# A change to a kernel

A Trainium2 kernel in raw Bass. Each change is traced through the code before it is run; then its result is given, and at the end why.

## The inputs

From the reference program:

~~~python
kernel_name = 'mk_conv_seq_d2_conv_nhwc512_r4_3c9ce2'
~~~

The reference program's inputs, by name, type and shape:

~~~text
x: float32 [4, 32, 32, 128]
L0_conv_attn_mask: float32 [16, 64, 64]
L0_conv_norm1_g: float32 [128]
L0_conv_norm1_b: float32 [128]
L0_conv_qkv_w: float32 [384, 128]
L0_conv_qkv_b: float32 [384]
L0_conv_proj_w: float32 [128, 128]
L0_conv_proj_b: float32 [128]
L0_conv_norm2_g: float32 [128]
L0_conv_norm2_b: float32 [128]
L0_conv_fc1_w: float32 [1024, 128]
L0_conv_fc1_b: float32 [1024]
L0_conv_fc2_w: float32 [128, 512]
L0_conv_fc2_b: float32 [128]
L1_conv_Wq: float32 [128, 16]
L1_conv_bq: float32 [16]
L1_conv_Wk: float32 [128, 16]
L1_conv_bk: float32 [16]
L1_conv_Wv: float32 [128, 128]
L1_conv_bv: float32 [128]
L1_conv_gamma: float32 [1]
~~~

## The kernel

This version passes the check below. Parts that the changes do not touch are left out, as marked.

~~~python
from contextlib import ExitStack
import concourse.bass as bass
import numpy as np
from concourse import mybir
F32 = mybir.dt.float32
F16 = mybir.dt.float16
BF16 = mybir.dt.bfloat16
ALU = mybir.AluOpType
ACT = mybir.ActivationFunctionType
AX = mybir.AxisListType
B, H, W, DIM = 4, 32, 32, 128
WIN, SHIFT = 8, 4
HEADS, HD = 16, 8
NWIN = (H // WIN) * (W // WIN)
WTOK = WIN * WIN
PAIRS = NWIN * B // 2
TOK = B * H * W
CHUNK = 512
CHUNKS = TOK // CHUNK
TPC = CHUNK // 128
# ... lines 21 to 23 left out
NB = H * W
# ... lines 25 to 28 left out
ROWS = 32
HP = HEADS // 2
MAXROW = 3 * HD
def at(start, size):
    return bass.ds(start, size)
def build(nc, t):
    ctx = ExitStack()
    with ctx:
        def sb(name, shape, dt=F32):
            return ctx.enter_context(nc.sbuf_tensor(name, shape, dt))
        def sem(name):
            return ctx.enter_context(nc.semaphore(name))
        qkv_w = sb("qkv_w", [128, 3 * DIM])
        qkv_b = sb("qkv_b", [33, 3 * DIM])
        g1b1 = sb("g1b1", [128, 4])
        w_scaled = sb("w_scaled", [128, 2 * HIDDEN])
        qkv_w16 = sb("qkv_w16", [128, 2, 3 * DIM], F16)
        qkv_b16 = sb("qkv_b16", [33, 3 * DIM], F16)
        sel33 = sb("sel33", [33, 128], F16)
        rope = sb("rope", [128, 2, 2, HD])
        ident = sb("ident", [128, 128])
        ident16 = sb("ident16", [128, 128], F16)
        identb = sb("identb", [128, 128], BF16)
        proj_w = sb("proj_w", [64, 2, DIM])
        proj_b = sb("proj_b", [128, DIM])
        fc1_w = sb("fc1_w", [128, 2 * HIDDEN])
        fc1_w16 = sb("fc1_w16", [128, 2, 2 * HIDDEN], F16)
        fc1_b = sb("fc1_b", [128, 2 * HBLK])
        fc1_bias = sb("fc1_bias", [128, 2 * HBLK])
        fc2_w = sb("fc2_w", [128, HBLK, DIM])
        fc2_ws = sb("fc2_ws", [128, HBLK, DIM])
        cols = sb("cols", [128, 4])
        fg_w = sb("fg_w", [128, 2, 64])
        fg_b = sb("fg_b", [64, 4])
        wv = sb("wv", [128, DIM])
        ln_const = sb("ln_const", [128, 3, TPC])
# ... lines 65 to 78 stand in the diff
        prep_dve = sem("prep_dve")
        prep_pe = sem("prep_pe")
        prep_pool = sem("prep_pool")
        ln_stats = sem("ln_stats")
        ln_pool = sem("ln_pool")
        ln_rstd = sem("ln_rstd")
        ln_norm = sem("ln_norm")
        ln_hi = sem("ln_hi")
# ... lines 87 to 93 stand in the diff
        r_done = sem("r_done")
        hi_done = sem("hi_done")
        lo_done = sem("lo_done")
# ... lines 97 to 99 left out
        s_done = sem("s_done")
# ... lines 101 to 103 left out
        t2_done = sem("t2_done")
        q2_ready = sem("q2_ready")
        st_done = sem("st_done")
# ... lines 107 to 109 left out
        pv_done = sem("pv_done")
        rec_done = sem("rec_done")
        norm_done = sem("norm_done")
        def wait(eng, s, value):
            if not isinstance(value, int) or value > 0:
                eng.wait_ge(s, value)
        N_LOADS = 20
        with ExitStack() as st:
            def tmp(name, shape, dt=F32):
                return st.enter_context(nc.sbuf_tensor(name, shape, dt))
# ... lines 120 to 129 left out
            with nc.Block() as block:
                @block.sync
                def _(sp):
                    for c in range(CHUNKS):
                        sp.dma_start(x_all[:, TPC * c:TPC * c + TPC, :],
                                     t["x"][:, TPC * c:TPC * c + TPC, :]).then_inc(x_loaded[c], 16)
                        if c == 0:
                            for dst, name in ((qkv_w, "qkv_w"), (qkv_b, "qkv_b"), (g1b1, "g1b1"), (ident16, "ident16"),
                                              (ident, "ident"), (sel33, "sel33")):
                                sp.dma_start(dst[:], t[name]).then_inc(loaded, 16)
                    for dst, name in ((rope, "rope"), (mask_f, "mask"), (identb, "identb"), (proj_w, "proj_w"),
                                      (proj_b, "proj_b"), (fc1_w, "fc1_w"), (fc1_b, "fc1_b"), (fc2_w, "fc2_w"),
                                      (cols, "cols"), (fg_w, "fg_w"), (fg_b, "fg_b"), (wv, "wv"), (ln_const, "ln_const"),
# ... lines 143 to 145 left out
                def _(dve):
                    def norm(c):
# ... lines 148 to 151 left out
                        for k in range(TPC):
                            last = dve.tensor_scalar(xn[:, c % 2, 128 * k:128 * k + 128], x_all[:, TPC * c + k, :],
                                                     rstd[:, c % 2, k:k + 1], nmr[:, c % 2, k:k + 1], ALU.mult, ALU.add)
# ... lines 155 to 161 stand in the diff
                            dve.wait_ge(x_loaded[c], 16)
                            if c >= 2:
                                dve.wait_ge(ln_rstd, c - 1)
# ... lines 165 to 171 left out
                        if 1 <= c <= CHUNKS:
# ... lines 173 to 176 left out
                    dve.tensor_scalar(w_scaled[:, 0:3 * DIM], qkv_w[:], g1b1[:, 0:1], WSCALE, ALU.mult, ALU.mult)\
                        .then_inc(prep_dve, 1)
                    dve.wait_ge(prep_dve, 1)
                    dve.tensor_copy(qkv_w16[:, 0, :], w_scaled[:, 0:3 * DIM]).then_inc(prep_dve, 1)
                    dve.wait_ge(prep_dve, 2)
                    dve.tensor_tensor(qkv_w16[:, 1, :], w_scaled[:, 0:3 * DIM], qkv_w16[:, 0, :], ALU.subtract)\
                        .then_inc(prep_dve, 1)
                    dve.wait_ge(prep_pe, 1)
                    dve.wait_ge(prep_dve, 3)
                    dve.tensor_tensor(w_scaled[0:33, 0:3 * DIM], ps[0:33, 2, 0:3 * DIM], qkv_b[:], ALU.add)\
                        .then_inc(prep_dve, 1)
                    dve.wait_ge(prep_dve, 4)
                    dve.tensor_scalar(qkv_b16[:], w_scaled[0:33, 0:3 * DIM], WSCALE, None, ALU.mult)\
                        .then_inc(prep_dve, 1)
                    dve.wait_ge(prep_dve, 5)
                    dve.scalar_tensor_tensor(out=qkv_b16[32:33, :], in0=w_scaled[32:33, 0:3 * DIM], scalar=WSCALE,
                                             in1=qkv_b16[32:33, :], op0=ALU.mult, op1=ALU.subtract)\
                        .then_inc(prep_dve, 1)
                    dve.wait_ge(prep_dve, 6)
                    dve.tensor_scalar(w_scaled[:], fc1_w[:], g1b1[:, 2:3], WSCALE, ALU.mult, ALU.mult)\
                        .then_inc(prep_dve, 1)
                    dve.wait_ge(prep_dve, 7)
                    dve.tensor_copy(fc1_w16[:, 0, :], w_scaled[:]).then_inc(prep_dve, 1)
                    dve.wait_ge(prep_dve, 8)
                    dve.tensor_tensor(fc1_w16[:, 1, :], w_scaled[:], fc1_w16[:, 0, :], ALU.subtract)\
                        .then_inc(prep_dve, 1)
                    dve.wait_ge(prep_pe, 2)
                    dve.tensor_tensor(fc1_bias[:], ps[:, 3, 0:2 * HBLK], fc1_b[:], ALU.add).then_inc(prep_dve, 1)
                    dve.wait_ge(prep_dve, 10)
                    dve.tensor_scalar(fc1_bias[:, 0:HBLK], fc1_bias[:, 0:HBLK], WSCALE, None, ALU.mult)\
                        .then_inc(prep_dve, 1)
                    dve.tensor_scalar(fc2_ws[:], fc2_w[:], 1.0 / WSCALE, None, ALU.mult).then_inc(prep_dve, 1)
                    m = mask_f[:]
                    dve.tensor_copy(mask16[:, 0], m).then_inc(prep_dve, 1)
                    dve.wait_ge(prep_dve, 13)
                    dve.tensor_tensor(mrest[:], m, mask16[:, 0], ALU.subtract).then_inc(prep_dve, 1)
                    dve.wait_ge(prep_dve, 14)
# ... lines 214 to 222 stand in the diff
                    for c in range(CHUNKS):
                        pool.wait_ge(ln_stats, 2 * c + 2)
                        if c >= 2:
# ... lines 226 to 235 left out
                            .then_inc(ln_rstd, 1)
                        pool.wait_ge(ln_hi, c + 1)
                        if c >= 2:
# ... lines 239 to 248 stand in the diff
                    for e in range(2):
                        pool.memset(v_hi[64 * e:64 * e + 64, :, :, e, :, HD:HD + 1], WSCALE).then_inc(prep_pool, 1)
                @block.scalar
                def _(act):
                    for c in range(CHUNKS):
# ... lines 254 to 259 left out
                def _(pe):
                    pe.wait_ge(loaded, 16 * N_LOADS)
                    for c in range(CHUNKS):
# ... lines 263 to 272 stand in the diff
                    for k in range(2 * HBLK):
                        last = pe.matmul(ps[:, 3, k:k + 1], fc1_w[:, 128 * k:128 * k + 128], g1b1[:, 3:4],
                                         start=True, stop=True)
                    last.then_inc(prep_pe, 1)
        with ExitStack() as st:
            def tmp(name, shape, dt=F32):
                return st.enter_context(nc.sbuf_tensor(name, shape, dt))
            ta = tmp("ta", [128, 2, 2, HEADS, HD])
            tb = tmp("tb", [128, 2, 2, HEADS, HD])
            rot = tmp("rot", [128, 2, 2, HEADS, HD])
            q_rows = tmp("q_rows", [128, 2, HEADS, ROWS], F16)
            k_rows = tmp("k_rows", [128, 2, HEADS, ROWS], F16)
            q_t = tmp("q_t", [128, 2, 4, 128], F16)
            k_t = tmp("k_t", [128, 2, 4, 4, 128], F16)
            q_t2 = tmp("q_t2", [128, 2, 4, 128], F16)
            mx = tmp("mx", [128, 2, HEADS])
            e_buf = tmp("e_buf", [128, 2, HEADS, WTOK])
            p_hi = tmp("p_hi", [128, 2, HEADS, WTOK], F16)
            p_lo = tmp("p_lo", [128, 2, HEADS, WTOK], F16)
            rec = tmp("rec", [128, 2, HP, 2])
# ... lines 293 to 298 stand in the diff
            FIRST, LAST = -2, PAIRS + 2
            LOOP_FROM, LOOP_TO = 4, PAIRS - 2
            def steps(eng, body):
                for n in range(FIRST, LOOP_FROM):
                    body(n, n // 2, n % 2)
                with eng.Fori(LOOP_FROM // 2, LOOP_TO // 2) as it:
                    for u in range(2):
                        body(it * 2 + u, it, u)
                for n in range(LOOP_TO, LAST + 1):
                    body(n, n // 2, n % 2)
            def valid(n, lag):
                return not isinstance(n, int) or 0 <= n - lag < PAIRS
            def turned_keys(copy, u, groups):
                for j in groups:
                    rows = slice(ROWS * j, ROWS * j + ROWS)
                    last = copy(k_t[rows, u, j], t1_ps[rows, 1])
                return last
            with nc.Block() as block:
# ... lines 317 to 364 stand in the diff
                        def keys(par):
# ... lines 366 to 382 stand in the diff
                            wait(pe, ka_ready, n + 1)
# ... lines 384 to 404 stand in the diff
                    dve.memset(q_rows[:], 0.0).then_inc(rows_set, 1)
                    dve.memset(k_rows[:], 0.0).then_inc(rows_set, 1)
                    dve.wait_ge(rows_set, 3)
                    dve.memset(k_rows[:, :, :, MAXROW:MAXROW + 2], MSCALE).then_inc(rows_set, 1)
# ... lines 409 to 415 stand in the diff
                                last = dve.tensor_tensor(dst[:, u], x,
                                                         rope[:, k].unsqueeze(2).broadcast_to([128, 2, HEADS, HD]), ALU.mult)
                            last.then_inc(rope_done, 1)
                        if valid(n, 0):
                            dve.wait_ge(s_done, n + 1)
                            dve.tensor_reduce(mx[:, u, :], ps[:, S_BANK:S_BANK + 2, :].rearrange("p b (h k) -> p (b h) k", h=8),
                                              AX.X, ALU.max).then_inc(max_done, 1)
                            dve.wait_ge(max_done, n + 1)
                            hi = q_rows[:, u, :, MAXROW]
                            lo = q_rows[:, u, :, MAXROW + 1]
                            dve.tensor_scalar(hi, mx[:, u, :], -1.0 / MSCALE, None, ALU.mult).then_inc(mhi_done, 1)
# ... lines 427 to 441 stand in the diff
                            turned_keys(dve.tensor_copy, v, (0, 1))
                            dve.tensor_copy(q_t[:, v], t1_ps[:, 0]).then_inc(qk_ready, 1)
                        if valid(n, 3):
                            i = n - 3
                            dve.wait_ge(pv_done, n - 2)
                            for r in range(2):
                                rows = slice(64 * r, 64 * r + 64)
                                last = dve.reciprocal(rec[rows, v], pv_ps[rows, :, :, r, HD])
                            last.then_inc(rec_done, 1)
                            dve.wait_ge(rec_done, n - 2)
                            for r in range(2):
                                rows = slice(64 * r, 64 * r + 64)
                                last = dve.tensor_tensor(
                                    a_all[rows, at(i, 1)].rearrange("p a e h d -> p h (a e) d"),
                                    pv_ps[rows, :, :, r, 0:HD],
                                    rec[rows, v].unsqueeze(3).broadcast_to([64, HP, 2, HD]), ALU.mult)
                            last.then_inc(norm_done, 1)
                    steps(dve, body)
                @block.scalar
                def _(act):
                    act.wait_ge(rows_set, 4)
                    act.wait_ge(prep_pool, 5)
                    def copy(out, in_):
# ... lines 465 to 477 stand in the diff
                            act.activation(e_buf[:, v], ps[:, ST_BANK:ST_BANK + 2, :].rearrange("p b (h q) -> p (b h) q", h=8),
                                           ACT.Exp).then_inc(exp_done, 1)
                        if valid(n, -1):
                            act.wait_ge(qk_ready, n + 2)
                            turned_keys(copy, v, (2, 3)).then_inc(ka_ready, 1)
# ... lines 483 to 488 stand in the diff
                                 rot[:, u, 0].unsqueeze(2).broadcast_to([128, HEADS, 2, HD]))
                            copy(k_rows[:, u].rearrange("p h (r d) -> p h r d", d=HD)[:, :, 0:3:2, :],
                                 rot[:, u, 1].unsqueeze(2).broadcast_to([128, HEADS, 2, HD])).then_inc(hi_done, 1)
                        if valid(n, 1):
                            act.wait_ge(exp_done, n)
                            wait(act, pv_done, n - 2)
                            copy(p_hi[:, v], e_buf[:, v]).then_inc(phi_done, 1)
                    steps(act, body)
                @block.gpsimd
                def _(pool):
                    pool.wait_ge(rows_set, 4)
                    def body(n, it, u):
                        v = 1 - u
                        if valid(n, -1):
                            pool.wait_ge(hi_done, n + 2)
                            pool.tensor_tensor(q_rows[:, v, :, 16:24], rot[:, v, 0], q_rows[:, v, :, 0:8], ALU.subtract)
                            pool.memset(q_rows[:, v, :, MAXROW:MAXROW + 2], 0.0)
                            pool.tensor_tensor(k_rows[:, v, :, 8:16], rot[:, v, 1], k_rows[:, v, :, 0:8], ALU.subtract)\
                                .then_inc(lo_done, 1)
                        if valid(n, -2):
                            pool.wait_ge(rope_done, n + 3)
                            wait(pool, hi_done, n + 1)
                            pool.tensor_tensor(
                                rot[:, u].rearrange("p a h (s d) -> p (a h) s d", s=2),
                                ta[:, u].rearrange("p a h (s d) -> p (a h) s d", s=2),
                                tb[:, u].rearrange("p a h (s d) -> p (a h) s d", s=2)[:, :, ::-1, :], ALU.add)\
                                .then_inc(r_done, 1)
                        if valid(n, 2):
                            pool.wait_ge(phi_done, n - 1)
                            pool.tensor_tensor(p_lo[:, u], e_buf[:, u], p_hi[:, u], ALU.subtract).then_inc(plo_done, 1)
# ... lines 519 to 543 left out
        with ExitStack() as st:
            def tmp(name, shape, dt=F32):
                return st.enter_context(nc.sbuf_tensor(name, shape, dt))
# ... lines 547 to 563 left out
            def steps(eng, body):
                body(0, 0, True, False)
                body(1, 1, True, True)
                with eng.Fori(1, CHUNKS // 2) as it:
                    for u in range(2):
                        body(it * 2 + u, u, True, True)
                body(CHUNKS, 0, False, True)
            with nc.Block() as block:
                @block.gpsimd
                def _(pool):
                    pool.wait_ge(norm_done, PAIRS)
                    def body(c, u, front, back):
                        if not front:
                            return
                        wait(pool, a_turned, c - 1)
                        pool.tensor_copy(a_s[:, u].rearrange("p t e d -> p (t e d)"),
                                         a_all[:, at(c * TPC, TPC)].rearrange("p t e h d -> p (t e h d)"))\
                            .then_inc(a_ready, 1)
                        wait(pool, x1_ready, c - 1)
                        pool.tensor_tensor(xb[:, u], x_all[:, at(c * TPC, TPC)],
                                           proj_b[:].unsqueeze(1).broadcast_to([128, TPC, DIM]), ALU.add).then_inc(xb_ready, 1)
                        pool.wait_ge(l2_stats, c * 2 + 2)
                        wait(pool, l2_norm, c - 1)
                        pool.tensor_tensor(veps[:, u, :], mv[:, u, :, 1], ln_const[:, 1, :], ALU.add).then_inc(l2_pool, 1)
                        pool.tensor_tensor(nmean[:, u, :], mv[:, u, :, 0], ln_const[:, 2, :], ALU.mult).then_inc(l2_pool, 1)
                        pool.wait_ge(l2_pool, c * 3 + 2)
                        pool.tensor_tensor(rstd[:, u, :], veps[:, u, :], ln_const[:, 0, :], ALU.pow).then_inc(l2_pool, 1)
                        pool.wait_ge(l2_pool, c * 3 + 3)
                        pool.tensor_tensor(nmr[:, u, :], nmean[:, u, :], rstd[:, u, :], ALU.mult).then_inc(l2_rstd, 1)
                        pool.wait_ge(l2_hi, c + 1)
                        wait(pool, l2_turned, c - 1)
                        pool.tensor_tensor(yl[:, u, :], yn[:, u, :], yh[:, u, :], ALU.subtract).then_inc(l2_lo, 1)
                    steps(pool, body)
                @block.tensor
                def _(pe):
                    pe.wait_ge(norm_done, PAIRS)
# ... lines 600 to 604 left out
                    def fc2(c, k):
                        pe.wait_ge(h_done, c * HBLK + k + 1)
                        pe.matmul(ps[:, 7, :], fc2_ws[:, k, :], hid[:, k % 2, :], start=(k == 0), stop=False,
                                  skip_group_check=True).then_inc(h_used, 1)
                    def body(c, u, front, back):
                        if front:
                            pe.wait_ge(a_ready, c + 1)
                            wait(pe, at_act, c)
                            wait(pe, at_dve, c)
                            for k in range(2 * TPC):
                                last = pe.matmul(ps[0:64, k // 4, 128 * (k % 4):128 * (k % 4) + 128],
                                                 a_s[:, u, k // 2, k % 2, :], ident[:], start=(k % 4 == 0), stop=True,
                                                 skip_group_check=True)
                            last.then_inc(a_turned, 1)
                        if back:
                            b = c - 1
                            v = 1 - u
                            for k in range(HBLK):
                                if k == 0:
                                    pe.wait_ge(l2_ready, b + 1)
                                wait(pe, silu_done, b * HBLK + (k - 1) if not isinstance(b, int) or b * HBLK + k > 1 else 0)
                                fc1(b, v, HBLK + k, 3 + 2 * (k % 2), gate_done)
                                wait(pe, h_done, b * HBLK + (k - 1) if not isinstance(b, int) or b * HBLK + k > 1 else 0)
                                fc1(b, v, k, 4 + 2 * (k % 2), up_done)
                                if k == 1:
                                    wait(pe, x2_done, b)
                                if k >= 1:
                                    fc2(b, k - 1)
                        if front:
                            pe.wait_ge(at_act, c + 1)
                            pe.wait_ge(at_dve, c + 1)
                            wait(pe, l2_ready, c)
                            for k in range(TPC):
                                for r in range(2):
                                    last = pe.matmul(ps[:, 2, 128 * k:128 * k + 128],
                                                     a_t[:, u, r, 2 * k:2 * k + 2, :],
                                                     proj_w[:, r, :], start=(k == 0 and r == 0), stop=(r == 1),
                                                     skip_group_check=True)
# ... lines 643 to 660 left out
                def _(dve):
                    def body(c, u, front, back):
                        if front:
                            dve.wait_ge(a_turned, c + 1)
                            wait(dve, prj_done, c - 1)
# ... lines 666 to 677 left out
                        if front:
                            dve.wait_ge(prj_done, c + 1)
                            dve.wait_ge(xb_ready, c + 1)
                            wait(dve, mlp_done, c - 1)
# ... lines 682 to 684 left out
                            wait(dve, l2_rstd, c - 1)
# ... lines 686 to 694 left out
                            wait(dve, l2_lo, c - 1)
# ... lines 696 to 704 left out
                def _(act):
                    def body(c, u, front, back):
                        if front:
                            act.wait_ge(a_turned, c + 1)
                            wait(act, prj_done, c - 1)
                            act.activation(a_t[:, u, :, TPC:2 * TPC, :],
                                           ps[0:64, 1, :].rearrange("p (k r q) -> p r k q", r=2, q=64), ACT.Copy).then_inc(at_act, 1)
                        if back:
                            b = c - 1
                            for k in range(HBLK):
                                act.wait_ge(gate_done, b * HBLK + k + 1)
                                if k >= 2 or not isinstance(b, int) or b > 0:
                                    act.wait_ge(h_done, b * HBLK + k - 1)
                                act.activation(sg[:, k % 2, :], ps[:, 3 + 2 * (k % 2), :], ACT.Silu,
                                               bias=fc1_bias[:, HBLK + k:HBLK + k + 1], scale=1.0 / WSCALE)\
                                    .then_inc(silu_done, 1)
                        if front:
                            act.wait_ge(l2_norm, c + 1)
                            wait(act, l2_turned, c - 1)
                            act.activation(yh[:, u, :], yn[:, u, :], ACT.Copy).then_inc(l2_hi, 1)
                        if back:
                            b = c - 1
                            act.wait_ge(mlp_done, b + 1)
                            act.activation(x2_all[:, :, at(b * 2, 2), :],
                                           ps[:, 7, :].rearrange("p (w b q) -> p b w q", w=2, b=B),
                                           ACT.Identity, bias=cols[:, 0:1], scale=1.0).then_inc(x2_done, 1)
                    steps(act, body)
        xs_ready = sem("xs_ready")
        fg_done = sem("fg_done")
# ... lines 734 to 740 stand in the diff
        mt_done = sem("mt_done")
        mrow_tmp = sem("mrow_tmp")
        mrow_ready = sem("mrow_ready")
# ... lines 744 to 754 left out
        with ExitStack() as st:
            def tmp(name, shape, dt=F32):
                return st.enter_context(nc.sbuf_tensor(name, shape, dt))
            xs = tmp("xs", [128, NB])
            fg = tmp("fg", [64, 2, NB])
            fgh = tmp("fgh", [64, 2, NB], F16)
            f_rows = tmp("f_rows", [128, NB], F16)
            g_rows = tmp("g_rows", [128, NB], F16)
            val = tmp("val", [128, BT, DIM])
# ... lines 764 to 774 left out
            with nc.Block() as block:
                @block.gpsimd
                def _(pool):
# ... lines 778 to 783 left out
                    pool.wait_ge(x2_done, CHUNKS)
                    pool.sem_inc(o_ready, 1)
                    def body(b, it, u):
                        pool.wait_ge(o_ready, b + 1)
                        pool.tensor_copy(xs[:], x2_all[:, at(b, 1)].rearrange("p a w q -> p (a w q)")).then_inc(xs_ready, 1)
                        for k in range(1, BT):
                            pool.wait_ge(exp4_done, b * BT + k + 1)
                            a = e4[:, 0, :] if False else None
                            pool.wait_ge(sum_done, b * BT + k)
                            pool.tensor_tensor(acc[:, k % 2, :], acc[:, (k + 1) % 2, :], e4[:, k % 3, :], ALU.add)\
                                .then_inc(sum_done, 1)
                    batches(pool, body)
                @block.tensor
                def _(pe):
                    pe.wait_ge(pads_set, 4)
                    def body(b, it, u):
                        pe.wait_ge(xs_ready, b + 1)
                        for k in range(2):
                            for n in range(2):
                                last = pe.matmul(ps[0:64, 2 * k + n, :], fg_w[:, k, :], xs[:, 512 * n:512 * n + 512],
                                                 start=True, stop=True)
                            last.then_inc(fg_done, 1)
                        for n in range(BT):
# ... lines 807 to 813 stand in the diff
                            if n >= 2:
                                pe.wait_ge(max4_done, b * BT + n - 1)
# ... lines 816 to 820 left out
                        for n in range(BT):
                            last = pe.matmul(ps[64:128, n // 4, 128 * (n % 4):128 * (n % 4) + 128],
                                             mx[:, n:n + 1].broadcast_to([128, 64]), ident[:], start=(n % 4 == 0),
                                             stop=True, skip_group_check=True)
# ... lines 825 to 849 left out
                def _(dve):
                    def body(b, it, u):
# ... lines 852 to 857 left out
                        for n in range(BT):
                            dve.wait_ge(s4_done, b * BT + n + 1)
                            dve.tensor_reduce(mx[:, n:n + 1],
                                              ps[:, 4 + 2 * (n % 2):6 + 2 * (n % 2), :].rearrange("p a b -> p (a b)"),
                                              AX.X, ALU.max).then_inc(max4_done, 1)
# ... lines 863 to 868 left out
                        dve.scalar_tensor_tensor(out=f_rows[96:97, :], in0=m96, scalar=-1.0 / MSCALE,
                                                 in1=mtmp[96:97, :], op0=ALU.mult, op1=ALU.subtract)\
# ... lines 871 to 880 left out
                        dve.tensor_scalar(rden[:], o4[:], cols[:, 2:3], cols[:, 1:2], ALU.add, ALU.mult)\
                            .then_inc(scaled_done, 1)
                        dve.wait_ge(scaled_done, b * 2 + 2)
                        dve.wait_ge(stored[u], it * 16 + 16)
                        dve.tensor_tensor(ob[:, u, :], rden[:], xs[:], ALU.add).then_inc(o_ready, 1)
                    batches(dve, body)
                @block.scalar
                def _(act):
                    def body(b, it, u):
                        for k in range(2):
# ... lines 891 to 897 stand in the diff
                            act.wait_ge(st4_done, b * BT + m + 1)
                            if m >= 3:
                                act.wait_ge(pv4_done, b * BT + m - 2)
                                act.wait_ge(sum_done, b * BT + m - 2)
                            act.activation(e4[:, m % 3, :], ps[:, 4 + 2 * (m % 2):6 + 2 * (m % 2), :]
                                           .rearrange("p a b -> p (a b)"), ACT.Exp).then_inc(exp4_done, 1)
                    batches(act, body)
                @block.sync
                def _(sp):
                    for u in range(2):
                        sp.sem_inc(stored[u], 16)
                    def body(b, it, u):
                        sp.wait_ge(o_ready, b + 2)
                        sp.dma_start(t["out"][at(b, 1)].rearrange("a p n -> (a p) n"), ob[:, u, :]).then_inc(stored[u], 16)
                    batches(sp, body)
                    for u in range(2):
                        sp.wait_ge(stored[u], 16 * (B // 2 + 1))
def _rope_tables():
    d1 = HD // 4
# ... lines 917 to 919 left out
    rows = np.broadcast_to(ang[:, None, :], (WIN, WIN, d1)).reshape(WTOK, d1)
    cols = np.broadcast_to(ang[None, :, :], (WIN, WIN, d1)).reshape(WTOK, d1)
# ... lines 922 to 926 left out
    both = np.stack([table * HD ** -0.5, table], 2)
    both = np.concatenate([both, both], 1)
# ... lines 929 to 945 left out
    both = np.stack([mask.transpose(1, 0, 2), mask.transpose(2, 0, 1)], 1)
# ... lines 947 to 986 left out
~~~

## The check

Each version is built for the chip and then run in the instruction-level simulator with its race detector on. The run must end, and the outputs must be finite and agree with the reference within bounds. A version can fail by a data race, a semaphore race, a deadlock, NaN or inf, wrong values, a read of memory that it has not written, or a refusal by the build. The simulator fills memory that was never written with NaN and refuses most reads of bytes that still belong to an earlier tile.

## Change 1, to the kernel above

~~~diff
--- before.py
+++ after.py
@@ -65,14 +65,14 @@
         ones = sb("ones", [128, 128])
         mask_f = sb("mask_f", [128, 2, NWIN, WTOK])
         mask16 = sb("mask16", [128, 3, 2, NWIN, WTOK], BF16)
-        mask_max = sb("mask_max", [128, 2, NWIN])
-        mask_any = sb("mask_any", [128, 2, NWIN])
+        mask_max = sb("mask_max", [128, 1])
+        mask_any = sb("mask_any", [128, 1])
         x_all = sb("x_all", [128, PAIRS, DIM])
         a_all = sb("a_all", [128, PAIRS, 2, HP, HD])
         until_mlp = ExitStack()
-        xn_all = until_mlp.enter_context(nc.sbuf_tensor("xn_all", [128, CHUNKS, 2, TPC, 128], F16))
-        v_hi = until_mlp.enter_context(nc.sbuf_tensor("v_hi", [128, PAIRS, HP, 2, 2, HD + 1], F16))
-        v_lo = until_mlp.enter_context(nc.sbuf_tensor("v_lo", [128, PAIRS, HP, 2, 2, HD + 1], F16))
+        xn_all = until_mlp.enter_context(nc.sbuf_tensor("xn_all", [128, PAIRS, 2, 128], F16))
+        v_hi = until_mlp.enter_context(nc.sbuf_tensor("v_hi", [128, 2, HP, 2, 2, HD + 1], F16))
+        v_lo = until_mlp.enter_context(nc.sbuf_tensor("v_lo", [128, 2, HP, 2, 2, HD + 1], F16))
         ps = ctx.enter_context(nc.psum_tensor("ps", [128, 8, 512], F32))
         loaded = sem("loaded")
         x_loaded = [sem(f"x_loaded{c}") for c in range(CHUNKS)]
@@ -87,7 +87,8 @@
         ln_lo = sem("ln_lo")
         ln_turned = sem("ln_turned")
         ln_ready = sem("ln_ready")
-        qkv_done = sem("qkv_done")
+        qk_done = sem("qk_done")
+        v_done = sem("v_done")
         rope_done = sem("rope_done")
         vhi_done = sem("vhi_done")
         vlo_done = sem("vlo_done")
@@ -155,7 +156,7 @@
                         last.then_inc(ln_norm, 1)
                     def ready(c):
                         dve.wait_ge(ln_turned, c + 1)
-                        dve.tensor_copy(xn_all[:, c].rearrange("p s t q -> p (s t q)"),
+                        dve.tensor_copy(xn_all[:, TPC * c:TPC * c + TPC].rearrange("p t s q -> p (t s q)"),
                                         ps[:, c % 2, :].bitcast(F16)).then_inc(ln_ready, 1)
                     for c in range(CHUNKS + 2):
                         if c < CHUNKS:
@@ -214,9 +215,9 @@
                     dve.tensor_copy(mask16[:, 1], mrest[:]).then_inc(prep_dve, 1)
                     dve.wait_ge(prep_dve, 15)
                     dve.tensor_tensor(mask16[:, 2], mrest[:], mask16[:, 1], ALU.subtract).then_inc(prep_dve, 1)
-                    for part in range(2):
-                        dve.tensor_reduce(mask_max[:, part, :], mask16[:, part, 0], AX.X, ALU.max,
-                                          apply_absolute_value=True).then_inc(prep_dve, 1)
+                    dve.wait_ge(prep_dve, 16)
+                    dve.tensor_reduce(mask_max[:], mask16[:, 1, 0].rearrange("p w k -> p (w k)"), AX.X, ALU.max,
+                                      apply_absolute_value=True).then_inc(prep_dve, 1)
                 @block.gpsimd
                 def _(pool):
                     pool.wait_ge(loaded, 16 * N_LOADS)
@@ -239,10 +240,9 @@
                             pool.wait_ge(ln_turned, c - 1)
                         pool.tensor_tensor(xl[:, c % 2, :], xn[:, c % 2, :], xh[:, c % 2, :], ALU.subtract)\
                             .then_inc(ln_lo, 1)
-                    pool.wait_ge(prep_dve, 18)
-                    pool.partition_all_reduce(mask_any[:].rearrange("p a w -> p (a w)"),
-                                              mask_max[:].rearrange("p a w -> p (a w)"), 128,
-                                              bass.bass_isa.ReduceOp.max).then_inc(prep_pool, 1)
+                    pool.wait_ge(prep_dve, 17)
+                    pool.partition_all_reduce(mask_any[:], mask_max[:], 128, bass.bass_isa.ReduceOp.max)\
+                        .then_inc(prep_pool, 1)
                     pool.memset(v_hi[:], 0.0).then_inc(prep_pool, 1)
                     pool.memset(v_lo[:], 0.0).then_inc(prep_pool, 1)
                     pool.wait_ge(prep_pool, 3)
@@ -263,10 +263,10 @@
                         pe.wait_ge(ln_lo, c + 1)
                         if c >= 2:
                             pe.wait_ge(ln_ready, c - 1)
-                        out = ps[:, c % 2, :].bitcast(F16).rearrange("p (s t q) -> p s t q", s=2, t=TPC)
+                        out = ps[:, c % 2, :].bitcast(F16).rearrange("p (t s q) -> p t s q", s=2, t=TPC)
                         for s, src in enumerate((xh, xl)):
                             for k in range(TPC):
-                                last = pe.transpose(out[:, s, k, :], src[:, c % 2, 128 * k:128 * k + 128], ident16[:])
+                                last = pe.transpose(out[:, k, s, :], src[:, c % 2, 128 * k:128 * k + 128], ident16[:])
                         last.then_inc(ln_turned, 1)
                     pe.matmul(ps[0:33, 2, 0:3 * DIM], g1b1[:, 1:2].broadcast_to([128, 33]), qkv_w[:], start=True,
                               stop=True).then_inc(prep_pe, 1)
@@ -293,6 +293,7 @@
             rows_set = st.enter_context(nc.semaphore("rows_set"))
             S_BANK, ST_BANK, QKV_BANK, T1_BANK, T2_BANK, PV_BANK = 0, 2, 4, 5, 6, 7
             qkv_ps = ps[:, QKV_BANK, :]
+            v_ps = ps[:, T2_BANK, 256:256 + DIM]
             t1_ps = ps[:, T1_BANK, :].bitcast(F16).rearrange("p (a c q) -> p a c q", a=2, c=4)
             t2_ps = ps[:, T2_BANK, 0:256].bitcast(F16).rearrange("p (c q) -> p c q", c=4)
             pv_ps = ps[:, PV_BANK, 0:HP * 4 * (HD + 1)].rearrange("p (h e r d) -> p h e r d", h=HP, e=2, r=2)
@@ -317,48 +318,33 @@
                 @block.tensor
                 def _(pe):
                     pe.wait_ge(ln_ready, CHUNKS)
-                    pe.wait_ge(prep_dve, 18)
+                    pe.wait_ge(prep_dve, 17)
                     pe.wait_ge(prep_pool, 5)
                     pe.wait_ge(rows_set, 4)
-                    def tokens(i, s):
-                        if isinstance(i, int):
-                            return xn_all[:, i // TPC, s, i % TPC, :]
-                        return xn_flat[:, at((i // TPC) * (2 * CHUNK) + (i % TPC) * 128 + s * CHUNK, 128)]
-                    xn_flat = xn_all[:].rearrange("p c s t q -> p (c s t q)")
-                    def project(i):
+                    def project(out, i, cols):
                         for n, (xs, ws) in enumerate(((0, 0), (0, 1), (1, 0))):
-                            pe.matmul(qkv_ps[:, 0:3 * DIM], tokens(i, xs), qkv_w16[:, ws, :], start=(n == 0), stop=False)
-                        pe.matmul(qkv_ps[:, 0:3 * DIM], sel33[:], qkv_b16[:], start=False, stop=True)\
-                            .then_inc(qkv_done, 1)
-                    def add_mask(bank, w, side, part):
-                        for b in range(2):
-                            mm = mask16[:, part, side, at(w, 1), :].broadcast_to([128, 8, WTOK])
-                            pe.matmul(ps[:, bank + b, :].rearrange("p (h k) -> p h k", h=8), identb[:], mm,
-                                      start=False, stop=False, skip_group_check=True)
-                    def any_part(part, w):
-                        return pe.value_load(mask_any[0:1, part, at(w, 1)].bitcast(mybir.dt.int32))
-                    def scores(bank, left, right, w, side):
-                        def heads(hs):
-                            for h in hs:
-                                for e in range(2):
-                                    last = pe.matmul(
-                                        ps[64 * e:64 * e + 64, bank + h // 8, WTOK * (h % 8):WTOK * (h % 8) + WTOK],
-                                        left(h, e), right(h, e), start=(h % 8 == 0), stop=(h >= HEADS - 2),
-                                        skip_group_check=True)
-                            return last
-                        heads(range(HEADS - 2))
-                        with pe.If(any_part(0, w) > 0):
-                            add_mask(bank, w, side, 0)
-                            with pe.If(any_part(1, w) > 0):
-                                add_mask(bank, w, side, 1)
-                                add_mask(bank, w, side, 2)
-                        return heads(range(HEADS - 2, HEADS))
+                            pe.matmul(out, xn_all[:, at(i, 1), xs, :].rearrange("p a q -> p (a q)"),
+                                      qkv_w16[:, ws, cols], start=(n == 0), stop=False, skip_group_check=True)
+                        return pe.matmul(out, sel33[:], qkv_b16[:, cols], start=False, stop=True,
+                                         skip_group_check=True)
+                    def scores(bank, left, right, w, side, parts):
+                        for part in range(parts):
+                            for b in range(2):
+                                mm = mask16[:, part, side, at(w, 1), :].broadcast_to([128, 8, WTOK])
+                                pe.matmul(ps[:, bank + b, :].rearrange("p (h k) -> p h k", h=8), identb[:], mm,
+                                          start=(part == 0), stop=False, skip_group_check=True)
+                        for h in range(HEADS):
+                            for e in range(2):
+                                last = pe.matmul(
+                                    ps[64 * e:64 * e + 64, bank + h // 8, WTOK * (h % 8):WTOK * (h % 8) + WTOK],
+                                    left(h, e), right(h, e), start=False, stop=True, skip_group_check=True)
+                        return last
                     def turn(out, rows):
                         for c in range(4):
                             last = pe.transpose(out[:, c, :], rows[:, 4 * c:4 * c + 4, :].rearrange("p h r -> p (h r)"),
                                                 ident16[:])
                         return last
-                    def body(n, it, u):
+                    def body(n, it, u, parts):
                         v = 1 - u
                         def queries(buf, par):
                             return lambda h, e: buf[:, par, h // 4, 64 * e:64 * e + 64]
@@ -366,17 +352,16 @@
                             return lambda h, e: k_t[:, par, h % 4, h // 4, 64 * e:64 * e + 64]
                         if valid(n, -2):
                             wait(pe, rope_done, n + 2)
-                            wait(pe, vlo_done, n + 2)
-                            project(n + 2)
+                            project(qkv_ps[:, 0:2 * DIM], n + 2, slice(0, 2 * DIM)).then_inc(qk_done, 1)
                         if valid(n, 0):
                             wait(pe, qk_ready, n + 1)
                             wait(pe, ka_ready, n + 1)
                             wait(pe, max_done, n)
-                            scores(S_BANK, queries(q_t, u), keys(u), it, 0).then_inc(s_done, 1)
+                            scores(S_BANK, queries(q_t, u), keys(u), it, 0, parts).then_inc(s_done, 1)
                         if valid(n, 1):
                             wait(pe, q2_ready, n)
                             wait(pe, exp_done, n - 1)
-                            scores(ST_BANK, keys(v), queries(q_t2, v), it if u else it - 1, 1).then_inc(st_done, 1)
+                            scores(ST_BANK, keys(v), queries(q_t2, v), it if u else it - 1, 1, parts).then_inc(st_done, 1)
                         if valid(n, -1):
                             wait(pe, lo_done, n + 2)
                             wait(pe, qk_ready, n + 1)
@@ -384,21 +369,28 @@
                             turn(t1_ps[:, 0], q_rows[:, v])
                             turn(t1_ps[:, 1], k_rows[:, v]).then_inc(t1_done, 1)
                         if valid(n, 3):
-                            i = n - 3
                             wait(pe, plo_done, n - 2)
                             wait(pe, norm_done, n - 3)
                             for hp in range(HP):
                                 out = pv_ps[:, hp].rearrange("p e r d -> p (e r d)")
                                 for k, (p, w) in enumerate(((p_hi, v_hi), (p_hi, v_lo), (p_lo, v_hi))):
                                     last = pe.matmul(out, p[:, v, 2 * hp:2 * hp + 2, :].rearrange("p h q -> p (h q)"),
-                                                     w[:, at(i, 1), hp].rearrange("p a e r d -> p (a e r d)"),
+                                                     w[:, v, hp].rearrange("p e r d -> p (e r d)"),
                                                      start=(k == 0 and hp == 0), stop=(k == 2), skip_group_check=True)
                             last.then_inc(pv_done, 1)
                         if valid(n, 0):
                             wait(pe, mlo_done, n + 1)
                             wait(pe, q2_ready, n)
                             turn(t2_ps, q_rows[:, u]).then_inc(t2_done, 1)
-                    steps(pe, body)
+                        if valid(n, 1):
+                            wait(pe, vlo_done, n - 1)
+                            wait(pe, q2_ready, n)
+                            project(v_ps, n - 1, slice(2 * DIM, 3 * DIM)).then_inc(v_done, 1)
+                    rest = pe.value_load(mask_any[0:1, 0:1].bitcast(mybir.dt.int32))
+                    with pe.If(rest > 0):
+                        steps(pe, lambda n, it, u: body(n, it, u, 3))
+                    with pe.If(rest < 1):
+                        steps(pe, lambda n, it, u: body(n, it, u, 1))
                 @block.vector
                 def _(dve):
                     dve.memset(k_t[:].bitcast(F32), 0.0).then_inc(rows_set, 1)
@@ -409,7 +401,7 @@
                     def body(n, it, u):
                         v = 1 - u
                         if valid(n, -2):
-                            dve.wait_ge(qkv_done, n + 3)
+                            dve.wait_ge(qk_done, n + 3)
                             wait(dve, r_done, n + 1)
                             x = qkv_ps[:, 0:2 * DIM].rearrange("p (a h d) -> p a h d", a=2, h=HEADS)
                             for dst, k in ((ta, 0), (tb, 1)):
@@ -427,15 +419,13 @@
                             dve.wait_ge(mhi_done, n + 1)
                             dve.scalar_tensor_tensor(out=lo, in0=mx[:, u, :], scalar=-1.0 / MSCALE, in1=hi,
                                                      op0=ALU.mult, op1=ALU.subtract).then_inc(mlo_done, 1)
-                        if valid(n, -2):
-                            dve.wait_ge(vhi_done, n + 3)
+                        if valid(n, 2):
+                            dve.wait_ge(vhi_done, n - 1)
                             for e in range(2):
                                 rows = slice(64 * e, 64 * e + 64)
                                 last = dve.tensor_tensor(
-                                    v_lo[rows, at(n + 2, 1), :, e, :, 0:HD].rearrange("p a h r d -> p (a h) r d"),
-                                    qkv_ps[rows, 2 * DIM:3 * DIM].rearrange("p (h r d) -> p h r d", r=2, d=HD),
-                                    v_hi[rows, at(n + 2, 1), :, e, :, 0:HD].rearrange("p a h r d -> p (a h) r d"),
-                                    ALU.subtract)
+                                    v_lo[rows, u, :, e, :, 0:HD], v_ps[rows, :].rearrange("p (h r d) -> p h r d", r=2, d=HD),
+                                    v_hi[rows, u, :, e, :, 0:HD], ALU.subtract)
                             last.then_inc(vlo_done, 1)
                         if valid(n, -1):
                             dve.wait_ge(t1_done, n + 2)
@@ -465,13 +455,6 @@
                         return act.activation(out, in_, ACT.Copy)
                     def body(n, it, u):
                         v = 1 - u
-                        if valid(n, -2):
-                            act.wait_ge(rope_done, n + 3)
-                            for e in range(2):
-                                rows = slice(64 * e, 64 * e + 64)
-                                last = copy(v_hi[rows, at(n + 2, 1), :, e, :, 0:HD].rearrange("p a h r d -> p (a h) r d"),
-                                            qkv_ps[rows, 2 * DIM:3 * DIM].rearrange("p (h r d) -> p h r d", r=2, d=HD))
-                            last.then_inc(vhi_done, 1)
                         if valid(n, 1):
                             act.wait_ge(st_done, n)
                             wait(act, plo_done, n - 2)
@@ -483,6 +466,14 @@
                         if valid(n, 0):
                             act.wait_ge(t2_done, n + 1)
                             copy(q_t2[:, u], t2_ps).then_inc(q2_ready, 1)
+                        if valid(n, 1):
+                            act.wait_ge(v_done, n)
+                            wait(act, pv_done, n - 2)
+                            for e in range(2):
+                                rows = slice(64 * e, 64 * e + 64)
+                                last = copy(v_hi[rows, v, :, e, :, 0:HD],
+                                            v_ps[rows, :].rearrange("p (h r d) -> p h r d", r=2, d=HD))
+                            last.then_inc(vhi_done, 1)
                         if valid(n, -2):
                             act.wait_ge(r_done, n + 3)
                             copy(q_rows[:, u, :, 0:16].rearrange("p h (r d) -> p h r d", r=2),
@@ -734,7 +725,7 @@
         fg_f32 = sem("fg_f32")
         fg_hi = sem("fg_hi")
         fg_ready = sem("fg_ready")
-        v_done = sem("v_done")
+        v4_done = sem("v4_done")
         v_ready = sem("v_ready")
         s4_done = sem("s4_done")
         max4_done = sem("max4_done")
@@ -807,7 +798,7 @@
                             last = pe.matmul(ps[:, 4 + n // 4, 128 * (n % 4):128 * (n % 4) + 128],
                                              xs[:, 128 * n:128 * n + 128], wv[:], start=(n % 4 == 0), stop=True,
                                              skip_group_check=True)
-                        last.then_inc(v_done, 1)
+                        last.then_inc(v4_done, 1)
                         pe.wait_ge(v_ready, b + 1)
                         pe.wait_ge(fg_ready, b * 2 + 2)
                         for n in range(BT):
@@ -891,7 +882,7 @@
                             act.wait_ge(fg_done, b * 2 + k + 1)
                             act.activation(fg[:, k, :], ps[0:64, 2 * k:2 * k + 2, :].rearrange("p a b -> p (a b)"),
                                            ACT.Identity, bias=fg_b[:, k:k + 1], scale=1.0).then_inc(fg_f32, 1)
-                        act.wait_ge(v_done, b + 1)
+                        act.wait_ge(v4_done, b + 1)
                         act.activation(val[:].rearrange("p n d -> p (n d)"), ps[:, 4:6, :].rearrange("p a b -> p (a b)"),
                                        ACT.Copy).then_inc(v_ready, 1)
                         for m in range(BT):
~~~

### Trace

1. Hunks in order.
 - `mask_max`, `mask_any` shrink to `[128, 1]`. `xn_all` becomes `[128, PAIRS, 2, 128]`. `v_hi`, `v_lo` become two slots.
 - `qkv_done` splits into `qk_done` and `v_done`.
 - `ready(c)` and the LN transposes use a `(t s q)` layout.
 - The mask reduction is one instruction over `mask16[:, 1, 0]`. Its waiters use 17.
 - `v_ps = ps[:, T2_BANK, 256:384]` is new, in bank 6.
 - On PE, `project` takes columns, `scores` puts the mask first, PV uses slot `v`, a V projection is added at lag 1, and two `pe.If` branches hold the whole loop.
 - On DVE, rope waits on `qk_done`, and `v_lo` moves to lag 2.
 - On ACT, the `v_hi` copy moves to lag 1, after the `q_t2` copy.
 - The last phase renames its semaphore to `v4_done`.

2. Prep counts. `prep_dve` increments: 1 to 9 through `fc1_w16[:, 1]`, 10 and 11 `fc1_bias`, 12 `fc2_ws`, 13 `mask16[:, 0]`, 14 `mrest`, 15 and 16 the other parts, 17 the reduction. `prep_pool`: all-reduce 1, memsets 2 and 3, two ones-column memsets 4 and 5. Every value waited for can be reached, and the reduction has `wait_ge(prep_dve, 16)` before it.

3. Layout. Each chunk has TPC = 4 pairs. `out[:, k, s, :]` has strides 256 and 128 fp16 elements, 1024 in all, one 2 KiB bank. `ready` copies it into `xn_all[:, 4c:4c+4]`, also 1024 elements. `xn_all[:, at(i, 1), xs, :]` gives `[128, 128]` for pair i. It matches.

4. Is the branch choice sound? Part 1 is the residual after the first bf16 part. A zero maximum has bits 0 and takes `rest < 1`; a positive float has positive int bits and takes `rest > 0`. If part 1 is zero, part 2 is the residual's remainder and is zero as well. Exactly one branch runs. `pe.wait_ge(prep_pool, 5)` precedes the load.

5. Accumulation bits in the scores. The part 0 matmul with `start=True` covers all 512 columns and 128 partitions of each bank, setting the bits. Heads with `start=False` then add. Sound in banks 0 to 3. In bank 6 the fp16 transposes and the V group are issued in sequence on PE, with no V group open when a transpose clears bits; data of `v_ps` remains.

6. Two-slot V buffers. For pair i, ACT writes at body i+1, slot `v` = i%2; DVE at body i+2, slot `u` = i%2; PV at body i+3, slot `v` = i%2. Reuse: ACT at body n waits `pv_done, n - 2`, so PV of pair n-3, the previous user of that slot, has finished. DVE's `v_lo` write for pair n-2 follows `vhi_done, n - 1`, whose ACT producer had waited for `pv_done` n-3. The ones columns persist, since copies touch only `0:HD`.

7. Does PV see `v_lo`? At body n-1 PE waited `vlo_done, n - 2`. For the last, n = 34, body 33 has no V projection. There `norm_done, 31` comes from DVE body 33, whose `v_lo` for pair 31 stands earlier in the strict FIFO. It reads the right slot.

8. Any cycle? PE body n waits for `vlo_done` n-1 from DVE body n; that needs `vhi_done` n-1 from ACT body n-1, which needs `v_done` n-1 from PE body n-1. DVE body n reaches it after `s_done` n+1, issued earlier in PE body n. Progress goes on.

9. Who touches bank 6 at the same time? PE body n ends:
`turn(t2_ps, q_rows[:, u]).then_inc(t2_done, 1)`, then `wait(pe, vlo_done, n - 1)`, `wait(pe, q2_ready, n)`, `project(v_ps, n - 1, ...)`.
ACT body n does `act.wait_ge(t2_done, n + 1)` and `copy(q_t2[:, u], t2_ps).then_inc(q2_ready, 1)`, making `q2_ready` n+1. Take n = 1: `t2_done` becomes 2, ACT begins reading bank 6 columns 0:256. PE waits `vlo_done, 0` (skipped) and `q2_ready, 1`, met by pair 0 and already demanded before the transpose. The projection then writes bank 6 columns 256:384 on all partitions while ACT reads. Nothing orders the two; an order would need 2. The same holds at n = 10: `q2_ready` 10 is asked, the pending copy gives 11. At n = 32 no new T2 transpose exists, so 32 is enough there only.

10. Do disjoint columns excuse it? The Trainium skill, on the PSUM page, states that two engines on one bank and 32-partition quadrant at the same time collide even at different addresses. All quadrants are shared here, so the bytes being separate does not help.

11. Is the other direction guarded? The T2 transpose of body n waits `mlo_done, n + 1` and `q2_ready, n`. DVE issues `v_lo` of pair n-2 right after that `mlo_done` increment, reading `v_ps` in bank 6. At n = 2, PE has `mlo_done` 3 and `q2_ready` 2 and starts the transpose, with no wait for `vlo_done` 1 until after it. This is a second unordered bank 6 pair. The ACT `v_hi` read of pair n-2 is different: for middle trips `lo_done` n+2 depends on `hi_done` n+2, issued by ACT after that copy, so it is covered.

12. Removed waits. `vlo_done` before the QK projection guarded the old V columns of bank 4. Those columns are unused now, and `rope_done, n + 2` covers the rest.

13. Weighing. Values, counts, slots and progress hold up. The shared bank 6 does not: PE writes V while ACT copies `t2_ps`, first at n = 1, and PE transposes while DVE reads `v_ps`, from n = 2. The first opens immediately after `t2_done` and should be met on ordinary schedules. The forecast is a PSUM bank conflict; the remaining doubt is whether the detector works by bank, and the check names such conflicts.

Verdict before the run: it fails with a data race (chance of passing: 14 in 100).

### Result

The version failed with a data race.

~~~text
PsumBankConflict: PSUM bank conflict (core 0): Activation READ(ps) and the earlier PE WRITE(ps) both use PSUM bank 6, partitions 0-31, and nothing orders them: the earlier instruction is PE instruction #226 and engine Activation is only synchronized with PE instructions through #223.
Prior Instruction I-1885 :  PE Matmult out=[dt.float32@ps_set+3328:[[4096, 128], [1, 128]]] in=[dt.float16@qkv_w16_set+256:[[768, 128], [1, 128]], dt.float16@xn_all_set+128:[[8192, 128], [1, 128]]] start_tensor_calc=False stop_tensor_calc=False tile_size=(128, 128) tile_position=(0, 0) 
Current Instruction I-3076 : ACT Activation wait:S[t2_done]>=2 out=[dt.float16@q_t2_set+512:[[1024, 128], [1, 512]]] in=[dt.float16@ps_set+6144:[[8192, 128], [1, 512]], 0, 1, 0] func=ActivationFunctionType.Copy  update:S[q2_ready]++1
~~~

## Trying a fix

Step 9 found this: `ps_set+3328` is `v_ps` for pair 0, `ps_set+6144` is `t2_ps` for pair 1, and PE #226 lies past ACT's bound #223. A repair needs `q2_ready` one higher before projecting; step 11's transpose needs `vlo_done`.

~~~diff
--- before.py
+++ after.py
@@ -381,9 +381,10 @@
                         if valid(n, 0):
                             wait(pe, mlo_done, n + 1)
+                            wait(pe, vlo_done, n - 1)
                             wait(pe, q2_ready, n)
                             turn(t2_ps, q_rows[:, u]).then_inc(t2_done, 1)
                         if valid(n, 1):
                             wait(pe, vlo_done, n - 1)
-                            wait(pe, q2_ready, n)
+                            wait(pe, q2_ready, n + 1 if valid(n, 0) else n)
                             project(v_ps, n - 1, slice(2 * DIM, 3 * DIM)).then_inc(v_done, 1)
                     rest = pe.value_load(mask_any[0:1, 0:1].bitcast(mybir.dt.int32))
~~~

Bank 6 now alternates: transpose, `q_t2` copy, V projection, `v_hi` copy, `v_lo` subtraction, next transpose. Body 32 asks for `q2_ready` 32, the last count. The added waits depend only on earlier PE work: the copy needs this body's `t2_done`, and `vlo_done` n-1 needs the previous body's `v_done`, so no cycle appears. The remaining risk is a later fault that the early stop hid, perhaps in left-out lines or the two-branch loop. Chance of passing: 84 in 100.

The patched version passed the check.

The pass confirms both orders in bank 6: PE projects V after the `q_t2` copy, and the T2 transpose follows the `v_lo` subtraction. That cures the fault and keeps the change; the patched version was not run on a chip. It gives up overlap of those steps, which one shared bank forbids anyway. The two edits ran together, so neither is proven alone, and the pass covers only the branch that the inputs selected.

## Why change 1 failed

The deciding rule is the Trainium skill's PSUM page: two engines on one bank and 32-partition quadrant at the same time collide, even at different columns. Before the change bank 6 held `t2_ps` alone in this phase, and V lay in bank 4, where `rope_done` and `vlo_done` guarded its reuse.

On a chip, overlapping accesses would raise `PSUM_COLLISION` and mostly give ACT wrong data, so harm is real (not run).

The trace in hindsight. The forecast of failure was right. Step 9 decided it, with the reported pair, bank and trip; step 10 supplied the bank rule. The result settles the doubt in step 13 about detection by bank.

Step 11's second pair, PE transposes against DVE reading `v_ps` from n = 2, was real by the code (not run alone). The patched version closes it, because `vlo_done` n-1 now precedes the transpose.

Step 11 closed the ACT `v_hi` read for middle trips only. At n = 31 `valid(n, -1)` fails, so no `lo_done` wait covers pair 29's copy. The trace also omitted ACT's `t2_ps` copy against DVE's `v_ps` read. The same added wait orders both, since `vlo_done` follows `vhi_done` and the copy follows the transpose.

One clause is false: step 13 says that the check names such conflicts, but the check lists a data race and a semaphore race and does not mention PSUM banks. Steps 6, 7 and 8 hold.

To carry over. When a change puts a second tensor into a PSUM bank already in use, recheck every wait by bank: after each access by one engine, ask whether the next access by another engine to any column of that bank in the same 32-partition quadrant is ordered, and compare the semaphore value awaited with the one the pending access will post.
